# A change to a kernel

A Trainium2 kernel in Tile. Each change is traced through the code before it is run; then its result is given, and at the end why.

## The inputs

From the reference program:

~~~python
kernel_name = 'mk_recurrent_d1_jaxref_r8_95ae8a'
_drawn_inputs = setup_inputs
def setup_inputs(seed: int=0):
    np.random.seed(seed)
    _w = jnp.asarray
    def _L0_attn_setup():
        import jax, jax.numpy as jnp
        import numpy as np
        D_MODEL, N_HEADS, LATENT, ROPE = (512, 128, 64, 64)
        HEAD_DIM = D_MODEL // N_HEADS
        B, S = (2, 128)
        key = jax.random.key(seed)
        ks = jax.random.split(key, 9)
        def w(k, i, o):
            return jax.random.normal(k, (i, o), dtype=jnp.float32) * (1.0 / np.sqrt(i))
        return {'x': jax.random.normal(ks[0], (B, S, D_MODEL), dtype=jnp.float32), 'Wq_down': w(ks[1], D_MODEL, LATENT), 'Wq_up': w(ks[2], LATENT, N_HEADS * HEAD_DIM), 'Wq_rope': w(ks[3], D_MODEL, N_HEADS * ROPE), 'Wkv_down': w(ks[4], D_MODEL, LATENT), 'Wk_up': w(ks[5], LATENT, N_HEADS * HEAD_DIM), 'Wv_up': w(ks[6], LATENT, N_HEADS * HEAD_DIM), 'Wk_rope': w(ks[7], D_MODEL, ROPE), 'Wo': w(ks[8], N_HEADS * HEAD_DIM, D_MODEL)}
    _L0_attn_in = _L0_attn_setup()
    def _L0_ffn_setup():
        import jax, jax.numpy as jnp
        import numpy as np
        LORA_SCALING = 1.0 / 2.0
        def _qlora_linear(x, wq, A, B):
            w = jnp.tile(wq, (1, 4))
            base = x @ w.T
            lora = x @ A.T @ B.T
            return base + lora * LORA_SCALING
        key = jax.random.key(seed)
        ks = jax.random.split(key, 10)
        d, h, r = (512, 1376, 2)
        return {'x': jax.random.normal(ks[0], (16, 1, d), dtype=jnp.float32), 'w1q': jax.random.normal(ks[1], (h, d // 4), dtype=jnp.float32) * 0.02, 'a1': jax.random.normal(ks[2], (r, d), dtype=jnp.float32) * 0.02, 'b1': jax.random.normal(ks[3], (h, r), dtype=jnp.float32) * 0.02, 'w3q': jax.random.normal(ks[4], (h, d // 4), dtype=jnp.float32) * 0.02, 'a3': jax.random.normal(ks[5], (r, d), dtype=jnp.float32) * 0.02, 'b3': jax.random.normal(ks[6], (h, r), dtype=jnp.float32) * 0.02, 'w2q': jax.random.normal(ks[7], (d, h // 4), dtype=jnp.float32) * 0.02, 'a2': jax.random.normal(ks[8], (r, h), dtype=jnp.float32) * 0.02, 'b2': jax.random.normal(ks[9], (d, r), dtype=jnp.float32) * 0.02}
    _L0_ffn_in = _L0_ffn_setup()
    _d = {'L0_attn_x': _L0_attn_in['x'], 'L0_attn_Wq_down': _L0_attn_in['Wq_down'], 'L0_attn_Wq_up': _L0_attn_in['Wq_up'], 'L0_attn_Wq_rope': _L0_attn_in['Wq_rope'], 'L0_attn_Wkv_down': _L0_attn_in['Wkv_down'], 'L0_attn_Wk_up': _L0_attn_in['Wk_up'], 'L0_attn_Wv_up': _L0_attn_in['Wv_up'], 'L0_attn_Wk_rope': _L0_attn_in['Wk_rope'], 'L0_attn_Wo': _L0_attn_in['Wo'], 'L0_ffn_w1q': _L0_ffn_in['w1q'], 'L0_ffn_a1': _L0_ffn_in['a1'], 'L0_ffn_b1': _L0_ffn_in['b1'], 'L0_ffn_w3q': _L0_ffn_in['w3q'], 'L0_ffn_a3': _L0_ffn_in['a3'], 'L0_ffn_b3': _L0_ffn_in['b3'], 'L0_ffn_w2q': _L0_ffn_in['w2q'], 'L0_ffn_a2': _L0_ffn_in['a2'], 'L0_ffn_b2': _L0_ffn_in['b2']}
    _x0 = _d['L0_attn_x']
    _d['L0_attn_x'] = jax.random.normal(jax.random.fold_in(jax.random.key(seed), 1), (8, 256, 512), dtype=_x0.dtype)
    del _x0
    return _d
def setup_inputs(seed=0):
    import zlib
    import numpy as np
    out = dict(_drawn_inputs(seed))
    spreads = {}
    factors = {}
    for name, (base, spread) in spreads.items():
        noise = np.random.default_rng([zlib.crc32(name.encode()), seed]).standard_normal(out[name].shape)
        drawn = base * np.exp(spread * noise) if base else spread * noise
        out[name] = jnp.asarray(drawn.astype(out[name].dtype))
    for name, factor in factors.items():
        out[name] = (out[name] * factor).astype(out[name].dtype)
    return out
~~~

## The kernel

This version passes the check below.

~~~python
from contextlib import ExitStack
import concourse.bass as bass
import concourse.tile as tile
from concourse import mybir
from concourse.bass import ds
from concourse.masks import make_identity
from concourse._compat import with_exitstack
F32 = mybir.dt.float32
AF = mybir.ActivationFunctionType
ALU = mybir.AluOpType
AX = mybir.AxisListType
PSUM = bass.MemoryType.PSUM
P = 128
B, S, D = 8, 256, 512
NT = B * S
KT = D // P
H, HD, R, LAT = 128, 4, 64, 64
NG, NI = 8, 8
TB = 512
NTB = NT // TB
F = 1376
FQ = F // 4
CH = [(0, 128), (128, 128), (256, 88)]
EPS = 1e-5
QSCALE = float((HD + R) ** -0.5)
@with_exitstack
def mla_ffn_gate_kernel(
    ctx: ExitStack,
    tc: tile.TileContext,
    x: bass.AP,
    w_down: bass.AP,
    w_kr: bass.AP,
    w_up: bass.AP,
    w_v: bass.AP,
    w_rope: bass.AP,
    w_o: bass.AP,
    kmask: bass.AP,
    w1t: bass.AP,
    w3t: bass.AP,
    a13: bass.AP,
    b13: bass.AP,
    w2t: bass.AP,
    a2: bass.AP,
    b2: bass.AP,
    out: bass.AP,
):
    nc = tc.nc
    ctx.enter_context(tc.manual_schedule())
    def pool(name, bufs, stack=ctx, **kw):
        return stack.enter_context(tc.tile_pool(name=name, bufs=bufs, **kw))
    const = pool("const", 1)
    ident = const.tile([P, P], F32, name="ident")
    make_identity(nc, ident)
    wupq_sb = const.tile([P, 4, P], F32, name="wupq_sb")
    wupk_sb = const.tile([P, 4, P], F32, name="wupk_sb")
    wv_sb = const.tile([P, 4, P], F32, name="wv_sb")
    mask_sb = const.tile([P, 8], F32, name="mask_sb")
    sides_sb = const.tile([P, 2], F32, name="sides_sb")
    vpads = [const.tile([P, 8, 4, 32], F32, name=f"vpad{n}") for n in range(2)]
    dram = pool("dram", 1, space=bass.MemoryType.DRAM)
    xs_d = [dram.tile([P, 7, 2, S], F32, name=f"xs_d{n}") for n in range(NTB)]
    cs_d = [dram.tile([P, TB], F32, name=f"cs_d{n}") for n in range(NTB)]
    krs_d = [dram.tile([R, TB], F32, name=f"kr_d{n}") for n in range(NTB)]
    sums_d = [dram.tile([P, 4, 2, P], F32, name=f"sums_d{n}") for n in range(32)]
    gates_d = [dram.tile([P, D], F32, name=f"gate_d{n}") for n in range(NT // P)]
    actp = pool("act", 4)
    wp = pool("wrope", 2)
    qcp = pool("qc", 2)
    qrp = pool("qr", 4)
    vp = pool("v", 2)
    wsp = pool("wsum", 2)
    xsp = pool("xsum", 1)
    qtp = pool("qt", 1)
    ps_all = pool("ps", 8, space=PSUM)
    def bank(name):
        return ps_all.tile([P, 512], F32, tag="b", name=name)
    blocks = [(2 * p + e, sg) for p in range(B // 2) for sg in range(8) for e in range(2)]
    acts, qks, qcms, valls, vpad_of, qrs = {}, {}, {}, {}, {}, {}
    units = 4 * len(blocks) // 2
    ropes, wsums, xsums = {}, {}, {}
    def load_act(b):
        if b < B:
            acts[b] = actp.tile([P, 3, S], F32, tag="act", name=f"act_{b}")
            cols = ds(b % 2 * S, S)
            nc.sync.dma_start(out=acts[b][:, 0, :], in_=cs_d[b // 2][:, cols])
            kr = krs_d[b // 2].rearrange("(a i) s -> i a s", a=2)[:, :, cols]
            for r in range(4):
                nc.sync.dma_start(out=acts[b][32 * r : 32 * r + 32, 1:3, :], in_=kr)
    def load_rope(j):
        if j < units:
            t = wp.tile([P, KT, 4 * R], F32, tag="w", name=f"w_{j}")
            sg, u = j // 4 % 8, j % 4
            nc.sync.dma_start(out=t, in_=w_rope[sg, u // 2][:, :, ds(u % 2 * 4 * R, 4 * R)])
            ropes[j] = t
    def sum_w(j):
        if j < units:
            t = wsp.tile([P, 4, 2, P], F32, tag="ws", name=f"ws_{j}")
            if j < 32:
                q = lambda a, k: ropes[j][:, 2 * k : 2 * k + 2, a::2]
                nc.gpsimd.tensor_add(t[:, 0], q(1, 0), q(1, 1))
                nc.gpsimd.tensor_sub(t[:, 1], t[:, 0], q(0, 0))
                nc.gpsimd.tensor_sub(t[:, 2], q(0, 0), q(1, 0))
                nc.gpsimd.tensor_sub(t[:, 3], q(0, 1), t[:, 1])
                nc.sync.dma_start(out=sums_d[j], in_=t)
            else:
                nc.sync.dma_start(out=t, in_=sums_d[j % 32])
            wsums[j] = t
    def sum_x(p, xnT):
        q = lambda k, e: xnT[:, 2 * k : 2 * k + 2, ds(e * S, S)]
        for i, of in ((0, q(0, 0)), (1, q(1, 0)), (2, q(1, 1))):
            nc.sync.dma_start(out=xs_d[p][:, i], in_=of)
        t = {i: xsp.tile([P, 2, S], F32, tag=f"x{i}", name=f"xt{i}_{p}") for i in range(3, 7)}
        for i, one, two in (
            (3, q(0, 1), q(0, 0)),
            (4, q(1, 1), t[3]),
            (5, q(1, 1), q(0, 1)),
            (6, q(1, 0), t[4]),
        ):
            nc.gpsimd.tensor_sub(t[i], one, two)
            nc.sync.dma_start(out=xs_d[p][:, i], in_=t[i])
    def load_xs(p):
        if p < B // 2:
            xsums[p] = {}
            for i in (0, 4, 5, 3, 1, 6, 2):
                xsums[p][i] = xsp.tile([P, 2, S], F32, tag=f"x{i}", name=f"x{i}_{p}")
                nc.sync.dma_start(out=xsums[p][i], in_=xs_d[p][:, i])
    def product(bank_, w, x, first):
        for c in range(2):
            nc.tensor.matmul(
                bank_,
                w[:, c],
                x[:, c],
                start=first and c == 0,
                stop=c == 1,
                skip_group_check=True,
            )
    class Project:
        def __init__(self, j):
            self.j = j
            self.n, self.u = 2 * (j // 4), j % 4
            w, self.s = ropes[j], wsums[j]
            self.a = lambda a, k: w[:, 2 * k : 2 * k + 2, a::2]
            self.x = xsums[j // 32]
            if self.u == 0:
                for n in (self.n, self.n + 1):
                    qrs[n] = qrp.tile([P, 2, 8, 4, 32], F32, tag="qr", name=f"qr_{n}")
            self.banks = []
            self.e = [qtp.tile([P, S], F32, tag=f"e{i}", name=f"e{i}_{j}") for i in range(4)]
        def out(self, a, e):
            return qrs[self.n + e][:, a, :, self.u, :]
        def split(self, t):
            return t.rearrange("p (q i) -> p q i", i=32)
        def first(self):
            for i, (w, x) in enumerate(
                ((self.a(0, 0), 0), (self.s[:, 1], 4), (self.s[:, 2], 5), (self.s[:, 0], 3))
            ):
                self.banks.append(bank(f"q{i}_{self.j}")[:, 0:S])
                product(self.banks[i], w, self.x[x], True)
        def take(self, i):
            nc.scalar.copy(self.e[i], self.banks[i])
        def join(self):
            m1, m6, m7, m5 = self.e
            nc.gpsimd.tensor_add(m6, m6, m1)
            nc.gpsimd.tensor_add(m7, m7, m6)
            nc.gpsimd.tensor_add(self.out(1, 1), self.split(m7), self.split(m5))
        def second(self):
            for i, w, x in ((0, self.a(0, 1), 1), (2, self.a(1, 1), 6), (3, self.s[:, 3], 2)):
                product(self.banks[i], w, self.x[x], False)
            nc.scalar.copy(self.out(0, 0), self.split(self.banks[0]))
        def end(self):
            nc.vector.tensor_add(self.out(1, 0), self.split(self.e[1]), self.split(self.banks[2]))
            nc.vector.tensor_add(self.out(0, 1), self.split(self.e[1]), self.split(self.banks[3]))
        def all(self):
            self.first()
            for i in (0, 2, 3, 1):
                self.take(i)
            self.join()
            self.second()
            self.end()
    def prepare(b, g):
        qk = bank(f"qk_{b}_{g}")
        nc.tensor.matmul(qk[:, :S], wupq_sb[:, g, :], acts[b][:, 0, :], start=True, stop=True)
        nc.tensor.matmul(qk[:, S:], wupk_sb[:, g, :], acts[b][:, 0, :], start=True, stop=True)
        qc = qcp.tile([P, S], F32, tag="qc", name=f"qc_{b}_{g}", bufs=3)
        nc.scalar.copy(qc, qk[:, :S])
        kc = qcp.tile([P, S], F32, tag="kc", name=f"kc_{b}_{g}", bufs=3)
        nc.scalar.mul(kc, qk[:, S:], QSCALE)
        qks[b, g] = qc, kc
    def spread(n):
        b, sg = blocks[n]
        qcm = qcp.tile([P, 8, 4, 32], F32, tag="qcm", name=f"qcm_{n}")
        nc.gpsimd.tensor_mul(
            qcm,
            qks[b, sg // 2][0].rearrange("p (q i) -> p q i", i=32).unsqueeze(2).to_broadcast([P, 8, 4, 32]),
            mask_sb[:, ds(4 * (sg % 2), 4)].unsqueeze(1).unsqueeze(3).to_broadcast([P, 8, 4, 32]),
        )
        qcms[n] = qcm
    def values(b):
        vall = vp.tile([P, 8, 8, 4, HD], F32, tag="vall", name=f"vall_{b}")
        flat = vall.rearrange("p k s r d -> p (k s r d)")
        for half in range(2):
            ps = bank(f"vps_{b}_{half}")
            for k in range(4):
                for t in range(4):
                    nc.tensor.matmul(
                        ps[32 * t : 32 * t + 32, ds(k * P, P)],
                        acts[b][:, 0, ds((4 * half + k) * 32, 32)],
                        wv_sb[:, t, :],
                        start=True,
                        stop=True,
                    )
            nc.scalar.copy(flat[:, ds(half * 512, 512)], ps)
        valls[b] = vall
    def place_values(n):
        b, sg = blocks[n]
        vpad = vpads[sg % 2]
        for t in range(4):
            rows = slice(32 * t, 32 * t + 32)
            nc.gpsimd.tensor_copy(vpad[rows, :, :, 8 * t + 4 * (sg % 2) :][..., :4], valls[b][rows, :, sg])
        vpad_of[n] = vpad
    def first_phase(between):
        st = ExitStack()
        fw = pool("fw", 1, st)
        wdn_sb = fw.tile([P, KT, P], F32, name="wdn_sb")
        ck_sb = fw.tile([P, KT, P], F32, name="ck_sb")
        cks_sb = fw.tile([P, 1], F32, name="cks_sb")
        w1_sb = fw.tile([P, F], F32, name="w1_sb")
        w3_sb = fw.tile([P, F], F32, name="w3_sb")
        b13_sb = fw.tile([98, F], F32, name="b13_sb")
        w2_sb = fw.tile([P, 3, D], F32, name="w2_sb")
        a2_sb = fw.tile([P, 4, 3, 32], F32, name="a2_sb")
        f1 = pool("f1", 1, st)
        f2 = pool("f2", 2, st)
        xts, xns, xnT, xsum, mids = {}, {}, {}, {}, {}
        def load_x(tb):
            xts[tb] = []
            for n in range(4):
                t = f1.tile([P, D], F32, tag="xt", name=f"xt_{tb}_{n}", bufs=6)
                nc.sync.dma_start(out=t, in_=x[ds(tb * TB + n * P, P), :])
                xts[tb].append(t)
        load_x(0)
        with tc.tile_pool(name="ckr", bufs=1) as ckr:
            kr_raw = ckr.tile([P, KT, R], F32, name="kr_raw")
            a_raw = ckr.tile([P, KT, 34], F32, name="a_raw")
            nc.sync.dma_start(out=kr_raw, in_=w_kr.rearrange("(c p) m -> p c m", p=P)[:, :, 0:R])
            nc.sync.dma_start(out=a_raw, in_=a13.rearrange("(c p) m -> p c m", p=P))
            nc.gpsimd.memset(ck_sb, 0.0)
            nc.gpsimd.memset(cks_sb, QSCALE)
            kr_eo = kr_raw.rearrange("p c (h i a) -> p c h i a", h=2, a=2)
            for j in range(4):
                nc.gpsimd.memset(cks_sb[32 * j : 32 * j + 2], 0.5)
                nc.gpsimd.tensor_copy(
                    ck_sb[:, :, ds(32 * j, 2)], a_raw[:, :, ds(32 * (j % 2), 2)]
                )
                nc.gpsimd.tensor_copy(
                    ck_sb[:, :, ds(32 * j + 2, 16)], kr_eo[:, :, j % 2, :, j // 2]
                )
        nc.sync.dma_start(out=wdn_sb, in_=w_down.rearrange("(c p) m -> p c m", p=P))
        for n in range(2):
            for k in range(2):
                nc.sync.dma_start(
                    out=b13_sb[64 * n + 32 * k : 64 * n + 32 * k + 2, :],
                    in_=b13[32 * k : 32 * k + 2, :],
                )
        nc.sync.dma_start(out=w1_sb, in_=w1t)
        nc.sync.dma_start(out=w3_sb, in_=w3t)
        load_x(1)
        def norm(tb):
            mv = f2.tile([P, 4, 2], F32, tag="mv", name=f"mv_{tb}")
            for n in range(4):
                s6 = f2.tile([P, 6], F32, tag="st", name=f"st_{tb}_{n}")
                nc.vector.bn_stats(s6, xts[tb][n])
                nc.vector.bn_aggr(mv[:, n, :], s6)
            ve = f2.tile([P, 4], F32, tag="ve", name=f"ve_{tb}")
            nc.vector.tensor_scalar_add(ve, mv[:, :, 1], EPS)
            sq = f2.tile([P, 4], F32, tag="sq", name=f"sq_{tb}")
            nc.scalar.activation(sq, ve, AF.Sqrt)
            r0 = f2.tile([P, 4], F32, tag="r0", name=f"r0_{tb}")
            nc.vector.reciprocal(r0, sq)
            e = f2.tile([P, 4], F32, tag="e", name=f"e_{tb}")
            nc.vector.tensor_mul(e, r0, r0)
            nc.vector.tensor_mul(e, e, ve)
            nc.vector.tensor_scalar(e, e, -0.5, 1.5, ALU.mult, ALU.add)
            rstd = f2.tile([P, 4], F32, tag="rstd", name=f"rstd_{tb}")
            nc.vector.tensor_mul(rstd, r0, e)
            xns[tb] = []
            for n in range(4):
                xn = xts[tb][n]
                nc.vector.tensor_scalar(
                    xn, xn, mv[:, n, 0:1], rstd[:, n : n + 1], ALU.subtract, ALU.mult
                )
                xns[tb].append(xn)
        def turn(tb):
            a = f1.tile([P, KT, TB], F32, tag="act1", name=f"act1_{tb}")
            xnT[tb] = a
            for n in range(4):
                pt = bank(f"xpt_{tb}_{n}")
                for c in range(KT):
                    nc.tensor.transpose(pt[:, ds(c * P, P)], xns[tb][n][:, ds(c * P, P)], ident)
                pt = pt.rearrange("p (c s) -> p c s", c=KT)
                if n % 2 == 0:
                    nc.scalar.copy(a[:, 0:KT, ds(n * P, P)], pt)
                else:
                    nc.vector.tensor_copy(a[:, 0:KT, ds(n * P, P)], pt)
            xs = f2.tile([P, TB], F32, tag="xs", name=f"xs_{tb}")
            xs2 = f1.tile([P, TB], F32, tag="tmp", name=f"xs2_{tb}")
            nc.vector.tensor_add(xs, a[:, 0, :], a[:, 1, :])
            nc.gpsimd.tensor_add(xs2, a[:, 2, :], a[:, 3, :])
            nc.vector.tensor_add(xs, xs, xs2)
            xsum[tb] = xs
        def over_xn(tb, name, weights):
            ps = bank(f"{name}_{tb}")
            for c in range(KT):
                nc.tensor.matmul(
                    ps, weights[:, c, :], xnT[tb][:, c, :], start=(c == 0), stop=(c == KT - 1)
                )
            return ps
        def narrow(tb):
            mid = f2.tile([P, TB], F32, tag="mid", name=f"mid_{tb}")
            nc.vector.tensor_scalar_mul(mid, over_xn(tb, "pm", ck_sb), cks_sb[:, 0:1])
            mids[tb] = mid
            for j in range(4):
                nc.sync.dma_start(
                    out=krs_d[tb][ds(16 * j, 16), :], in_=mid[32 * j + 2 : 32 * j + 18, :]
                )
        def down(tb):
            c = f1.tile([P, TB], F32, tag="tmp", name=f"c_{tb}")
            nc.scalar.copy(c, over_xn(tb, "pp", wdn_sb))
            nc.sync.dma_start(out=cs_d[tb], in_=c)
            sum_x(tb, xnT[tb])
        sets, hTs, h4s, mid2ps = {}, {}, {}, {}
        def low(tb, u):
            n, qp = divmod(u, 2)
            off, rows = CH[n]
            sets[tb, u] = []
            for i in range(2):
                cols = ds((2 * qp + i) * FQ + off, rows)
                for k in range(2):
                    ps = bank(f"p{'xy'[k]}_{tb}_{u}_{i}")
                    r = slice(64 * i + 32 * k, 64 * i + 32 * k + 2)
                    nc.tensor.matmul(
                        ps[:rows, :], b13_sb[r, cols], mids[tb][r, :], start=True, stop=False
                    )
                    sets[tb, u].append(ps)
        def main(tb, u):
            n, qp = divmod(u, 2)
            off, rows = CH[n]
            if qp == 0:
                hTs[tb, n] = f2.tile([P, 4, TB], F32, tag="hT", name=f"hT_{tb}_{n}")
            for i in range(2):
                q = 2 * qp + i
                cols = ds(q * FQ + off, rows)
                px, py = sets[tb, u][2 * i : 2 * i + 2]
                nc.tensor.matmul(px[:rows, :], w1_sb[:, cols], xsum[tb], start=False, stop=True)
                nc.tensor.matmul(py[:rows, :], w3_sb[:, cols], xsum[tb], start=False, stop=True)
                gate = f2.tile([P, TB], F32, tag="gate", name=f"gate_{tb}_{u}_{i}")
                nc.scalar.activation(gate[:rows, :], px[:rows, :], AF.Silu)
                nc.vector.tensor_mul(hTs[tb, n][:rows, q, :], gate[:rows, :], py[:rows, :])
        def low_out(tb, n):
            off, rows = CH[n]
            h = hTs.pop((tb, n))
            if n == 0:
                mid2ps[tb] = bank(f"pm2_{tb}")
                h4s[tb] = f1.tile([P, 3, TB], F32, tag="h4", name=f"h4_{tb}")
            for q in range(4):
                nc.tensor.matmul(
                    mid2ps[tb][32 * q : 32 * q + 32, :],
                    a2_sb[:rows, q, n, :],
                    h[:rows, q, :],
                    start=(n == 0),
                    stop=(n == 2),
                )
            if n == 2:
                nc.gpsimd.memset(h4s[tb][64:96, n, :], 0.0)
            h4 = h4s[tb][:rows, n, :]
            h4b = f1.tile([P, TB], F32, tag="h4b", name=f"h4b_{tb}_{n}")
            nc.gpsimd.tensor_add(h4, h[:rows, 0, :], h[:rows, 1, :])
            nc.gpsimd.tensor_add(h4b[:rows], h[:rows, 2, :], h[:rows, 3, :])
            nc.gpsimd.tensor_add(h4, h4, h4b[:rows])
            if n == 2:
                m2 = mid2ps.pop(tb)
                to = h4s[tb][96:128, n, :]
                nc.scalar.mul(to, m2[0:32], 0.5)
                for q in range(1, 4):
                    nc.vector.scalar_tensor_tensor(
                        to, m2[32 * q : 32 * q + 32], 0.5, to, ALU.mult, ALU.add
                    )
        def gate_out(tb):
            for n in range(4):
                tt = ds(n * P, P)
                pf = bank(f"pf_{tb}_{n}")
                for k in range(3):
                    nc.tensor.matmul(
                        pf, h4s[tb][:, k, tt], w2_sb[:, k, :], start=(k == 0), stop=(k == 2)
                    )
                gs = f2.tile([P, D], F32, tag="gs", name=f"gs_{tb}_{n}")
                nc.scalar.activation(gs, pf, AF.Silu)
                nc.sync.dma_start(out=gates_d[4 * tb + n], in_=gs)
        norm(0)
        turn(0)
        narrow(0)
        between(0)
        for to, of in ((a2_sb, a2), (w2_sb, w2t), (w2_sb[96:98, 2, :], b2[0:2, :])):
            nc.sync.dma_start(out=to, in_=of)
        down(0)
        for tb in range(NTB):
            more = tb + 1 < NTB
            for u in range(6):
                low(tb, u)
                main(tb, u)
                if u in (2, 4):
                    low_out(tb, u // 2 - 1)
                if u == 1 and more:
                    norm(tb + 1)
                if u == 1 and tb + 2 < NTB:
                    load_x(tb + 2)
                if tb == NTB - 2 and u == 1:
                    between(1)
                if not more:
                    between(u + 2)
            if more:
                turn(tb + 1)
                low_out(tb, 2)
                narrow(tb + 1)
                down(tb + 1)
            else:
                low_out(tb, 2)
            gate_out(tb)
        between(8)
        st.close()
    def set_up():
        raw = qrp.tile([P, 2, 8, 4, 32], F32, tag="qr", name="raw")
        raw = raw.rearrange("p a q u i -> p (a q u i)")
        up_raw, v_raw = raw[:, 0 : 8 * P], raw[:, 8 * P : 8 * P + H * HD]
        nc.sync.dma_start(out=up_raw, in_=w_up.rearrange("l g m -> l (g m)"))
        nc.sync.dma_start(out=v_raw[64:128, :], in_=w_v)
        for t in range(4):
            nc.sync.dma_start(out=mask_sb[32 * t : 32 * t + 32, :], in_=kmask[0:32, :])
        nc.gpsimd.memset(wupq_sb[64:128], 0.0)
        nc.gpsimd.memset(wupk_sb[0:64], 0.0)
        nc.gpsimd.memset(wv_sb[0:64], 0.0)
        up = up_raw.rearrange(
            "l (g h u z j i d) -> l g h u z j i d", g=4, h=2, u=2, z=2, i=2, d=HD
        )
        vr = v_raw.rearrange("l (s u j i d) -> l s u j i d", s=8, u=2, i=2, d=HD)
        for r in range(4):
            for h in range(2):
                to = slice(32 * r + 16 * h, 32 * r + 16 * h + 16)
                of = up[:, :, h, r % 2, 0, :, r // 2, :]
                for w_sb, rows in ((wupq_sb, slice(0, 64)), (wupk_sb, slice(64, 128))):
                    nc.gpsimd.tensor_copy(
                        w_sb[rows, :, to].rearrange("l g (j d) -> l g j d", d=HD), of[rows]
                    )
            for t in range(4):
                nc.gpsimd.tensor_copy(
                    wv_sb[64:128, t, :].rearrange("l (s r d) -> l s r d", s=8, d=HD)[:, :, r],
                    vr[64:128, :, r % 2, t, r // 2, :],
                )
        nc.vector.tensor_reduce(
            sides_sb, mask_sb.rearrange("p (n e) -> p e n", e=2), AX.X, ALU.add
        )
        for n, v in enumerate(vpads):
            nc.gpsimd.memset(v, 0.0)
            for t in range(4):
                nc.gpsimd.memset(v[32 * t : 32 * t + 32, :, :, 8 * t + 4 - 4 * n :][..., :4], 1.0)
    def between(step):
        if step == 0:
            set_up()
        elif step == 1:
            load_act(0)
            load_act(1)
            for j in range(2):
                load_rope(j)
        elif step == 2:
            load_xs(0)
            for j in range(2):
                sum_w(j)
            prepare(0, 0)
            prepare(1, 0)
            spread(0)
        elif step == 3:
            values(0)
            values(1)
            place_values(0)
        elif step < 8:
            Project(step - 4).all()
            load_rope(step - 2)
            if step < 6:
                sum_w(step - 2)
        else:
            sum_w(4)
            sum_w(5)
            load_act(2)
            load_act(3)
    first_phase(between)
    w2p = pool("wo", 1)
    wo_sb = w2p.tile([P, KT, D], F32, name="wo_sb")
    wo = w_o.rearrange("(c e u t i d) m -> e u t i d c m", e=2, u=2, t=4, i=2, d=HD)
    for r in range(4):
        for t in range(4):
            for e in range(2):
                p = 32 * r + 8 * t + 4 * e
                nc.sync.dma_start(out=wo_sb[p : p + 4], in_=wo[e, r % 2, t, r // 2])
    prp = pool("pr", 6)
    tp = pool("pt", 3)
    smp = pool("sm", 2)
    op = pool("out", 2)
    scs, nmxs, prs, pts, accs, outT = {}, {}, {}, {}, {}, {}
    def score(n, f):
        b, sg = blocks[n]
        qcm, qr, kc, a = qcms[n], qrs[n], qks[b, sg // 2][1], acts[b]
        sc = [bank(f"sc_{n}_{f}_{r}").rearrange("p (h k) -> p h k", h=2) for r in range(4)]
        for part in range(3):
            for h in range(2):
                q = 2 * f + h
                for r in range(4):
                    rows = slice(32 * r, 32 * r + 32)
                    if part == 0:
                        lhs, rhs = qcm[rows, q], kc[rows, :]
                    else:
                        lhs, rhs = qr[rows, part - 1, q], a[rows, part, :]
                    nc.tensor.matmul(
                        sc[r][:, h, :],
                        lhs.rearrange("p t i -> p (t i)"),
                        rhs,
                        start=(part == 0 and h == 0),
                        stop=(part == 2),
                        skip_group_check=True,
                    )
        scs[n, f] = sc
    def maxima(n, f):
        nmx = smp.tile([P, 4, 2], F32, tag="nmx", name=f"nmx_{n}_{f}")
        for r in range(4):
            nc.vector.tensor_reduce(nmx[:, r, :], scs[n, f][r], AX.X, ALU.max, negate=True)
        nmxs[n, f] = nmx
    def exponentials(n, f, r):
        p = prp.tile([P, 2, S], F32, tag="pr", name=f"pr_{n}_{f}_{r}")
        for h in range(2):
            nc.scalar.activation(
                p[:, h, :], scs[n, f][r][:, h, :], AF.Exp, bias=nmxs[n, f][:, r, h : h + 1]
            )
        prs[n, f, r] = p
    def transpose(n, f, r):
        if f % 2 == 0:
            pts[n, f // 2, r] = tp.tile([P, 8, 4, 32], F32, tag=f"pt{r}", name=f"pt_{n}_{f}_{r}")
        nc.vector.transpose(
            pts[n, f // 2, r].rearrange("p k q i -> p q k i")[:, ds(2 * (f % 2), 2)],
            prs.pop((n, f, r)).rearrange("p h (k j) -> p h k j", j=32),
        )
    avs = {}
    def weigh(n, half):
        vpad = vpad_of[n]
        if half == 0:
            avs[n] = bank(f"av_{n}")
        av = avs[n]
        pt = [pts.pop((n, half, r)) for r in range(4)]
        for k in range(8):
            for r in range(4):
                nc.tensor.matmul(
                    av[32 * r : 32 * r + 32, ds(half * P, P)],
                    vpad[:, k, r, :],
                    pt[r][:, k].rearrange("p q i -> p (q i)"),
                    start=(k == 0),
                    stop=(k == 7),
                    skip_group_check=True,
                )
    def gather(n, cols=ds(0, S)):
        b, sg = blocks[n]
        if n not in accs:
            accs[n] = [
                smp.tile([P, S], F32, tag=f"acc{what}{sg % 2}{b % 2}", name=f"acc{what}_{n}", bufs=1)
                for what in range(2)
            ]
        for what in (1, 0):
            side = (sg + what) % 2
            nc.scalar.activation(
                accs[n][what][:, cols], avs[n][:, cols], AF.Copy, scale=sides_sb[:, side : side + 1]
            )
        if sg % 2:
            for what in (1, 0):
                one, two = accs[n - 2][what][:, cols], accs[n][what][:, cols]
                nc.gpsimd.tensor_add(one, one, two)
    def normalize(n, cols=ds(0, S)):
        b, sg = blocks[n]
        x, y = accs[n - 2]
        if sg == 1 and b not in outT:
            outT[b] = op.tile([P, 4, S], F32, tag="outT", name=f"outT_{b}", bufs=3)
        if n not in recs:
            recs[n] = smp.tile([P, S], F32, tag="rec", name=f"rec_{n}", bufs=1)
        rec = recs[n][:, cols]
        nc.vector.stream_shuffle(rec, y[:, cols], [i ^ 4 for i in range(32)])
        nc.vector.reciprocal(rec, rec)
        nc.vector.scalar_tensor_tensor(
            outT[b][:, sg // 2, cols], x[:, cols], 1.0, rec, ALU.mult, ALU.mult
        )
    recs = {}
    gxs = {}
    def load_out(b, n, spare=False):
        g, xr = (
            prp.tile([P, D], F32, tag="pr", name=f"{what}_{b}_{n}")
            if spare
            else op.tile([P, D], F32, tag=what, name=f"{what}_{b}_{n}", bufs=1)
            for what in ("g", "xr")
        )
        nc.sync.dma_start(out=g, in_=gates_d[2 * b + n])
        nc.sync.dma_start(out=xr, in_=x[ds(b * S + n * P, P), :])
        gxs[b, n] = g, xr
    pos = {}
    def put(b, n, chunks):
        if (b, n) not in pos:
            pos[b, n] = bank(f"po_{b}_{n}")
        for c in chunks:
            nc.tensor.matmul(
                pos[b, n],
                outT[b][:, c, ds(n * P, P)],
                wo_sb[:, c, :],
                start=(c == 0),
                stop=(c == KT - 1),
            )
    def give(b, n):
        g, xr = gxs.pop((b, n))
        nc.vector.tensor_mul(g, pos[b, n], g)
        nc.gpsimd.tensor_add(g, g, xr)
        nc.sync.dma_start(out=out[ds(b * S + n * P, P), :], in_=g)
    def finish(b, n):
        put(b, n, range(KT))
        give(b, n)
    last = len(blocks) - 1
    outs = {}
    for p in range(B // 2 - 1):
        for i in range(4):
            outs[16 * p + 17 + i] = 2 * p + i // 2, i % 2
    outs[last - 1] = outs.pop(16 * (B // 2 - 2) + 20)
    for n, (b, sg) in enumerate(blocks):
        for half in range(2):
            one, two = 2 * half, 2 * half + 1
            j = 2 * n + half + 4
            if half and n in outs:
                load_out(*outs[n])
            score(n, one)
            score(n, two)
            maxima(n, one)
            maxima(n, two)
            for r in range(4):
                exponentials(n, one, r)
            if j < units:
                pj = Project(j)
                pj.first()
                for r, i in enumerate((0, 2, 3, 1)):
                    exponentials(n, two, r)
                    pj.take(i)
                pj.join()
                pj.second()
            else:
                for r in range(4):
                    exponentials(n, two, r)
            for r in range(4):
                transpose(n, one, r)
            for r in range(2):
                transpose(n, two, r)
            if j < units:
                pj.end()
            for r in range(2, 4):
                transpose(n, two, r)
            if j < units and j % 32 == 31:
                load_xs(j // 32 + 1)
            if j + 2 < 32:
                sum_w(j + 1 if j + 1 >= 6 else units)
            load_rope(j + 2)
            if j + 2 >= 32:
                if j + 2 == 32:
                    sum_w(j + 1)
                sum_w(j + 2)
            if half == 0:
                if n + 2 <= last and blocks[n + 2][1] % 2 == 0:
                    prepare(blocks[n + 2][0], blocks[n + 2][1] // 2)
                if n < last:
                    spread(n + 1)
                if n >= 2 and blocks[n - 2][1] % 2:
                    normalize(n - 2)
                if n >= 1:
                    weigh(n - 1, 0)
                    weigh(n - 1, 1)
                    gather(n - 1)
                    place_values(n)
                if (sg == 7 and b % 2) or (sg == 0 and b and b % 2 == 0):
                    if b + 1 < B:
                        values(b + 1)
                if sg == 2 and b >= 2:
                    load_act(b + 2)
            elif n in outs:
                finish(*outs[n])
    early, late = ds(0, P), ds(P, P)
    weigh(last, 0)
    gather(last, early)
    for b in (B - 2, B - 1):
        for i in range(2):
            put(b, i, range(KT - 1))
    weigh(last, 1)
    gather(last, late)
    load_out(B - 2, 0)
    load_out(B - 2, 1, True)
    load_out(B - 1, 0, True)
    load_out(B - 1, 1, True)
    normalize(last - 1)
    normalize(last, early)
    put(B - 2, 0, [KT - 1])
    put(B - 2, 1, [KT - 1])
    put(B - 1, 0, [KT - 1])
    give(B - 2, 0)
    give(B - 2, 1)
    normalize(last, late)
    put(B - 1, 1, [KT - 1])
    give(B - 1, 0)
    give(B - 1, 1)
def _layouts(i):
    import numpy as np
    f = np.float32
    a = {k[3:]: np.asarray(v, f) for k, v in i.items()}
    def upper(w):
        o = np.zeros((LAT, NG, 2, 64), f)
        o[..., :32] = w.reshape(LAT, NG, 2, 32)
        return o.reshape(LAT, NG, P)
    rope = a["attn_Wq_rope"].reshape(KT, P, NG, 2, 2, 4, R)
    rope = rope.transpose(2, 4, 1, 0, 5, 3, 6).reshape(NG, 2, P, KT, 512)
    kmask = np.zeros((2, 64, NI), f)
    for n in range(NI):
        kmask[:, HD * n : HD * n + HD, n] = 1.0
    a13 = np.zeros((D, 34), f)
    a13[:, 0:2], a13[:, 32:34] = a["ffn_a1"].T, a["ffn_a3"].T
    b13 = np.zeros((34, F), f)
    b13[0:2], b13[32:34] = a["ffn_b1"].T, a["ffn_b3"].T
    w2 = np.zeros((3 * P, D), f)
    w2[:FQ] = a["ffn_w2q"].T
    a2 = np.zeros((4, 3 * P, 32), f)
    a2[:, :FQ, 0:2] = a["ffn_a2"].T.reshape(4, FQ, 2)
    b2 = np.zeros((4, 32, D), f)
    b2[:, 0:2] = a["ffn_b2"].T
    return {
        "x": a["attn_x"].reshape(NT, D),
        "w_down": np.concatenate([a["attn_Wq_down"], a["attn_Wkv_down"]], axis=1),
        "w_kr": np.concatenate([a["attn_Wk_rope"], a["attn_Wk_rope"]], axis=1),
        "w_up": np.concatenate([upper(a["attn_Wq_up"]), upper(a["attn_Wk_up"])], axis=0),
        "w_v": a["attn_Wv_up"],
        "w_rope": rope,
        "w_o": a["attn_Wo"],
        "kmask": kmask.reshape(P, NI),
        "w1t": a["ffn_w1q"].T,
        "w3t": a["ffn_w3q"].T,
        "a13": a13,
        "b13": b13,
        "w2t": w2.reshape(3, P, D).transpose(1, 0, 2),
        "a2": a2.reshape(4, 3, P, 32).transpose(2, 0, 1, 3),
        "b2": b2.reshape(P, D),
    }
def kernel(**inputs):
    import numpy as _np
    import concourse.bacc as _bacc
    import concourse.tile as _tile
    from concourse.bass_utils import run_bass_kernel_spmd as _run
    nc = _bacc.Bacc("TRN2", target_bir_lowering=False, num_devices=1)
    arrays, args = {}, []
    for name, a in _layouts(inputs).items():
        a = _np.ascontiguousarray(a)
        arrays[f"in_{name}_dram"] = a
        args.append(nc.dram_tensor(f"in_{name}_dram", a.shape, F32, kind="ExternalInput").ap())
    args.append(nc.dram_tensor("out_0_dram", (NT, D), F32, kind="ExternalOutput").ap())
    with _tile.TileContext(nc) as tc:
        mla_ffn_gate_kernel(tc, *args)
    r = _run(nc, [arrays], core_ids=[0])
    return r.results[0]["out_0_dram"].reshape(B, S, D)
~~~

## The check

Each version is built for the chip and then run in the instruction-level simulator with its race detector on. The run must end, and the outputs must be finite and agree with the reference within bounds. A version can fail by a data race, a semaphore race, a deadlock, NaN or inf, wrong values, a read of memory that it has not written, or a refusal by the build. The simulator fills memory that was never written with NaN and refuses most reads of bytes that still belong to an earlier tile. Tile gives a tile its slot at its first write; tiles of one tag take their slots in the order in which the code first writes them, while other ready work may be reordered; a deadlock over slots is found when the kernel is built. The race detector takes semaphore waits and drains, with what follows from them, as order. Queue order serves between TensorE's matmuls and transposes, except in the row-tile case below; on another engine it does not order a compute instruction's write after an earlier compute instruction's read, whatever the distance. It also counts as data races, when nothing orders them, two engines on one PSUM bank and 32-partition quadrant, reads included; two matmuls from different row tiles of one tiling mode into one bank and quadrant; and two Pool instructions in which different Q7 cores both read or both write the same 16 partitions, the cores being counted from each operand's start partition. A wait on an engine's compute instruction covers its earlier compute instructions. Most reads of SBUF or PSUM bytes last written under another tensor's name are refused, padding included.

## Change 1, to the kernel above

~~~diff
--- before.py
+++ after.py
@@ -21,6 +21,7 @@
 F = 1376
 FQ = F // 4
 CH = [(0, 128), (128, 128), (256, 88)]
+NCH = 11
 EPS = 1e-5
 QSCALE = float((HD + R) ** -0.5)
 @with_exitstack
@@ -124,16 +125,13 @@
             for i in (0, 4, 5, 3, 1, 6, 2):
                 xsums[p][i] = xsp.tile([P, 2, S], F32, tag=f"x{i}", name=f"x{i}_{p}")
                 nc.sync.dma_start(out=xsums[p][i], in_=xs_d[p][:, i])
+    def on_columns(to, w, x, start, stop):
+        for t in range(4):
+            tile_ = slice(32 * t, 32 * t + 32)
+            nc.tensor.matmul(to[tile_], w[:, tile_], x, start=start, stop=stop, skip_group_check=True)
     def product(bank_, w, x, first):
         for c in range(2):
-            nc.tensor.matmul(
-                bank_,
-                w[:, c],
-                x[:, c],
-                start=first and c == 0,
-                stop=c == 1,
-                skip_group_check=True,
-            )
+            on_columns(bank_, w[:, c], x[:, c], first and c == 0, c == 1)
     class Project:
         def __init__(self, j):
             self.j = j
@@ -179,8 +177,8 @@
             self.end()
     def prepare(b, g):
         qk = bank(f"qk_{b}_{g}")
-        nc.tensor.matmul(qk[:, :S], wupq_sb[:, g, :], acts[b][:, 0, :], start=True, stop=True)
-        nc.tensor.matmul(qk[:, S:], wupk_sb[:, g, :], acts[b][:, 0, :], start=True, stop=True)
+        on_columns(qk[:, :S], wupq_sb[:, g, :], acts[b][:, 0, :], True, True)
+        on_columns(qk[:, S:], wupk_sb[:, g, :], acts[b][:, 0, :], True, True)
         qc = qcp.tile([P, S], F32, tag="qc", name=f"qc_{b}_{g}", bufs=3)
         nc.scalar.copy(qc, qk[:, :S])
         kc = qcp.tile([P, S], F32, tag="kc", name=f"kc_{b}_{g}", bufs=3)
@@ -224,9 +222,9 @@
         wdn_sb = fw.tile([P, KT, P], F32, name="wdn_sb")
         ck_sb = fw.tile([P, KT, P], F32, name="ck_sb")
         cks_sb = fw.tile([P, 1], F32, name="cks_sb")
-        w1_sb = fw.tile([P, F], F32, name="w1_sb")
-        w3_sb = fw.tile([P, F], F32, name="w3_sb")
-        b13_sb = fw.tile([98, F], F32, name="b13_sb")
+        w1_sb = fw.tile([P, NCH, P], F32, name="w1_sb")
+        w3_sb = fw.tile([P, NCH, P], F32, name="w3_sb")
+        b13_sb = fw.tile([98, NCH, P], F32, name="b13_sb")
         w2_sb = fw.tile([P, 3, D], F32, name="w2_sb")
         a2_sb = fw.tile([P, 4, 3, 32], F32, name="a2_sb")
         f1 = pool("f1", 1, st)
@@ -238,6 +236,20 @@
                 t = f1.tile([P, D], F32, tag="xt", name=f"xt_{tb}_{n}", bufs=6)
                 nc.sync.dma_start(out=t, in_=x[ds(tb * TB + n * P, P), :])
                 xts[tb].append(t)
+        def load_chunks(to, of):
+            of = of.rearrange("p (q f) -> p q f", q=4)
+            nc.sync.dma_start(
+                out=to[:, 0:8].rearrange("p (q n) m -> p q (n m)", q=4), in_=of[:, :, 0:256]
+            )
+            nc.sync.dma_start(out=to[:, 8:11, 0:88], in_=of[:, 0:3, 256:344])
+            nc.sync.dma_start(
+                out=to[:, 8:10, 96:128],
+                in_=of[:, 3, 256:320].rearrange("p (m i) -> p m i", m=2),
+            )
+            nc.sync.dma_start(out=to[:, 10, 96:120], in_=of[:, 3, 320:344])
+        for t in (w1_sb, w3_sb, b13_sb):
+            nc.gpsimd.memset(t[:, 8:11, 88:96], 0.0)
+            nc.gpsimd.memset(t[:, 10, 120:128], 0.0)
         load_x(0)
         with tc.tile_pool(name="ckr", bufs=1) as ckr:
             kr_raw = ckr.tile([P, KT, R], F32, name="kr_raw")
@@ -258,12 +270,11 @@
         nc.sync.dma_start(out=wdn_sb, in_=w_down.rearrange("(c p) m -> p c m", p=P))
         for n in range(2):
             for k in range(2):
-                nc.sync.dma_start(
-                    out=b13_sb[64 * n + 32 * k : 64 * n + 32 * k + 2, :],
-                    in_=b13[32 * k : 32 * k + 2, :],
+                load_chunks(
+                    b13_sb[64 * n + 32 * k : 64 * n + 32 * k + 2], b13[32 * k : 32 * k + 2, :]
                 )
-        nc.sync.dma_start(out=w1_sb, in_=w1t)
-        nc.sync.dma_start(out=w3_sb, in_=w3t)
+        load_chunks(w1_sb, w1t)
+        load_chunks(w3_sb, w3t)
         load_x(1)
         def norm(tb):
             mv = f2.tile([P, 4, 2], F32, tag="mv", name=f"mv_{tb}")
@@ -311,9 +322,7 @@
         def over_xn(tb, name, weights):
             ps = bank(f"{name}_{tb}")
             for c in range(KT):
-                nc.tensor.matmul(
-                    ps, weights[:, c, :], xnT[tb][:, c, :], start=(c == 0), stop=(c == KT - 1)
-                )
+                on_columns(ps, weights[:, c, :], xnT[tb][:, c, :], c == 0, c == KT - 1)
             return ps
         def narrow(tb):
             mid = f2.tile([P, TB], F32, tag="mid", name=f"mid_{tb}")
@@ -327,41 +336,53 @@
             c = f1.tile([P, TB], F32, tag="tmp", name=f"c_{tb}")
             nc.scalar.copy(c, over_xn(tb, "pp", wdn_sb))
             nc.sync.dma_start(out=cs_d[tb], in_=c)
-            sum_x(tb, xnT[tb])
         sets, hTs, h4s, mid2ps = {}, {}, {}, {}
+        def pair(u):
+            return [2 * (i % 4) + i // 4 if i < 8 else i for i in range(2 * u, min(2 * u + 2, NCH))]
         def low(tb, u):
-            n, qp = divmod(u, 2)
-            off, rows = CH[n]
             sets[tb, u] = []
-            for i in range(2):
-                cols = ds((2 * qp + i) * FQ + off, rows)
+            for i, c in enumerate(pair(u)):
                 for k in range(2):
                     ps = bank(f"p{'xy'[k]}_{tb}_{u}_{i}")
                     r = slice(64 * i + 32 * k, 64 * i + 32 * k + 2)
-                    nc.tensor.matmul(
-                        ps[:rows, :], b13_sb[r, cols], mids[tb][r, :], start=True, stop=False
-                    )
+                    nc.tensor.matmul(ps, b13_sb[r, c], mids[tb][r, :], start=True, stop=False)
                     sets[tb, u].append(ps)
         def main(tb, u):
-            n, qp = divmod(u, 2)
-            off, rows = CH[n]
-            if qp == 0:
+            n = u // 2
+            if u % 2 == 0:
                 hTs[tb, n] = f2.tile([P, 4, TB], F32, tag="hT", name=f"hT_{tb}_{n}")
-            for i in range(2):
-                q = 2 * qp + i
-                cols = ds(q * FQ + off, rows)
+            h = hTs[tb, n]
+            for i, c in enumerate(pair(u)):
                 px, py = sets[tb, u][2 * i : 2 * i + 2]
-                nc.tensor.matmul(px[:rows, :], w1_sb[:, cols], xsum[tb], start=False, stop=True)
-                nc.tensor.matmul(py[:rows, :], w3_sb[:, cols], xsum[tb], start=False, stop=True)
+                on_columns(px, w1_sb[:, c], xsum[tb], False, True)
+                on_columns(py, w3_sb[:, c], xsum[tb], False, True)
                 gate = f2.tile([P, TB], F32, tag="gate", name=f"gate_{tb}_{u}_{i}")
-                nc.scalar.activation(gate[:rows, :], px[:rows, :], AF.Silu)
-                nc.vector.tensor_mul(hTs[tb, n][:rows, q, :], gate[:rows, :], py[:rows, :])
+                nc.scalar.activation(gate, px, AF.Silu)
+                if c < 8:
+                    nc.vector.tensor_mul(h[:, c // 2, :], gate, py)
+                else:
+                    m = c - 8
+                    nc.vector.tensor_mul(h[0:96, m, :], gate[0:96], py[0:96])
+                    nc.vector.tensor_mul(
+                        h[32 * m : 32 * m + 32, 3, :], gate[96:128], py[96:128]
+                    )
+        def fold(tb, n):
+            rows = CH[n][1]
+            h = hTs[tb, n]
+            if n == 0:
+                h4s[tb] = f1.tile([P, 3, TB], F32, tag="h4", name=f"h4_{tb}")
+            if n == 2:
+                nc.gpsimd.memset(h4s[tb][64:96, n, :], 0.0)
+            h4 = h4s[tb][:rows, n, :]
+            h4b = f1.tile([P, TB], F32, tag="h4b", name=f"h4b_{tb}_{n}")
+            nc.gpsimd.tensor_add(h4, h[:rows, 0, :], h[:rows, 1, :])
+            nc.gpsimd.tensor_add(h4b[:rows], h[:rows, 2, :], h[:rows, 3, :])
+            nc.gpsimd.tensor_add(h4, h4, h4b[:rows])
         def low_out(tb, n):
-            off, rows = CH[n]
+            rows = CH[n][1]
             h = hTs.pop((tb, n))
             if n == 0:
                 mid2ps[tb] = bank(f"pm2_{tb}")
-                h4s[tb] = f1.tile([P, 3, TB], F32, tag="h4", name=f"h4_{tb}")
             for q in range(4):
                 nc.tensor.matmul(
                     mid2ps[tb][32 * q : 32 * q + 32, :],
@@ -371,13 +392,6 @@
                     stop=(n == 2),
                 )
             if n == 2:
-                nc.gpsimd.memset(h4s[tb][64:96, n, :], 0.0)
-            h4 = h4s[tb][:rows, n, :]
-            h4b = f1.tile([P, TB], F32, tag="h4b", name=f"h4b_{tb}_{n}")
-            nc.gpsimd.tensor_add(h4, h[:rows, 0, :], h[:rows, 1, :])
-            nc.gpsimd.tensor_add(h4b[:rows], h[:rows, 2, :], h[:rows, 3, :])
-            nc.gpsimd.tensor_add(h4, h4, h4b[:rows])
-            if n == 2:
                 m2 = mid2ps.pop(tb)
                 to = h4s[tb][96:128, n, :]
                 nc.scalar.mul(to, m2[0:32], 0.5)
@@ -386,16 +400,20 @@
                         to, m2[32 * q : 32 * q + 32], 0.5, to, ALU.mult, ALU.add
                     )
         def gate_out(tb):
+            pfs = [bank(f"pf_{tb}_{n}") for n in range(4)]
+            for ks in ((0, 1), (2,)):
+                for n in range(4):
+                    for k in ks:
+                        on_columns(
+                            pfs[n], h4s[tb][:, k, ds(n * P, P)], w2_sb[:, k, :], k == 0, k == 2
+                        )
             for n in range(4):
-                tt = ds(n * P, P)
-                pf = bank(f"pf_{tb}_{n}")
-                for k in range(3):
-                    nc.tensor.matmul(
-                        pf, h4s[tb][:, k, tt], w2_sb[:, k, :], start=(k == 0), stop=(k == 2)
-                    )
                 gs = f2.tile([P, D], F32, tag="gs", name=f"gs_{tb}_{n}")
-                nc.scalar.activation(gs, pf, AF.Silu)
+                nc.scalar.activation(gs, pfs[n], AF.Silu)
                 nc.sync.dma_start(out=gates_d[4 * tb + n], in_=gs)
+        idle = bank("idle")
+        for n in range(16):
+            nc.tensor.transpose(idle[:, ds(n % 4 * P, P)], ident, ident)
         norm(0)
         turn(0)
         narrow(0)
@@ -409,13 +427,18 @@
                 low(tb, u)
                 main(tb, u)
                 if u in (2, 4):
+                    fold(tb, u // 2 - 1)
                     low_out(tb, u // 2 - 1)
                 if u == 1 and more:
                     norm(tb + 1)
+                if u == 2:
+                    sum_x(tb, xnT[tb])
                 if u == 1 and tb + 2 < NTB:
                     load_x(tb + 2)
                 if tb == NTB - 2 and u == 1:
                     between(1)
+                if u == 5:
+                    fold(tb, 2)
                 if not more:
                     between(u + 2)
             if more:
@@ -426,6 +449,7 @@
             else:
                 low_out(tb, 2)
             gate_out(tb)
+        nc.scalar.activation(cks_sb, cks_sb, AF.Exp)
         between(8)
         st.close()
     def set_up():
@@ -610,17 +634,13 @@
         if (b, n) not in pos:
             pos[b, n] = bank(f"po_{b}_{n}")
         for c in chunks:
-            nc.tensor.matmul(
-                pos[b, n],
-                outT[b][:, c, ds(n * P, P)],
-                wo_sb[:, c, :],
-                start=(c == 0),
-                stop=(c == KT - 1),
+            on_columns(
+                pos[b, n], outT[b][:, c, ds(n * P, P)], wo_sb[:, c, :], c == 0, c == KT - 1
             )
-    def give(b, n):
+    def give(b, n, engine=nc.gpsimd):
         g, xr = gxs.pop((b, n))
         nc.vector.tensor_mul(g, pos[b, n], g)
-        nc.gpsimd.tensor_add(g, g, xr)
+        engine.tensor_add(g, g, xr)
         nc.sync.dma_start(out=out[ds(b * S + n * P, P), :], in_=g)
     def finish(b, n):
         put(b, n, range(KT))
@@ -654,6 +674,8 @@
             else:
                 for r in range(4):
                     exponentials(n, two, r)
+            if n == last - 1 and half:
+                finish(*outs[n])
             for r in range(4):
                 transpose(n, one, r)
             for r in range(2):
@@ -688,14 +710,13 @@
                         values(b + 1)
                 if sg == 2 and b >= 2:
                     load_act(b + 2)
-            elif n in outs:
+            elif n in outs and n != last - 1:
                 finish(*outs[n])
     early, late = ds(0, P), ds(P, P)
     weigh(last, 0)
     gather(last, early)
-    for b in (B - 2, B - 1):
-        for i in range(2):
-            put(b, i, range(KT - 1))
+    for i in range(2):
+        put(B - 2, i, range(KT - 1))
     weigh(last, 1)
     gather(last, late)
     load_out(B - 2, 0)
@@ -704,15 +725,15 @@
     load_out(B - 1, 1, True)
     normalize(last - 1)
     normalize(last, early)
-    put(B - 2, 0, [KT - 1])
-    put(B - 2, 1, [KT - 1])
+    normalize(last, late)
+    put(B - 1, 0, range(KT - 1))
+    for i in range(2):
+        put(B - 2, i, [KT - 1])
     put(B - 1, 0, [KT - 1])
-    give(B - 2, 0)
-    give(B - 2, 1)
-    normalize(last, late)
-    put(B - 1, 1, [KT - 1])
-    give(B - 1, 0)
-    give(B - 1, 1)
+    put(B - 1, 1, range(KT))
+    for b in (B - 2, B - 1):
+        for i in range(2):
+            give(b, i, nc.vector if (b, i) == (B - 1, 1) else nc.gpsimd)
 def _layouts(i):
     import numpy as np
     f = np.float32
~~~

### Trace

1. Inventory, in diff order.
- `NCH = 11`: a constant.
- `on_columns`: one matmul becomes four of 32 columns, each on its own PSUM quadrant. It is used in `product`, `prepare`, `over_xn`, `main`, `gate_out` and `put`.
- `w1_sb`, `w3_sb`, `b13_sb`: shape becomes 11 chunks of 128, with `load_chunks` and memsets of the gaps.
- `down`: loses `sum_x(tb, xnT[tb])`.
- `pair`, `low`, `main`: new chunk order. Chunks 8 to 10 carry quarter 3's tail in columns 96 on.
- `fold`: split out of `low_out`. It creates `h4s` and runs the Pool sums.
- `gate_out`: four banks are open at once.
- `idle`: one bank, 16 transposes.
- Main loop of `first_phase`: `fold` calls, and `sum_x` at `u == 2`. Pool tags x3 to x6 are touched.
- An `Exp` on `cks_sb` before `between(8)`.
- `give` gets an engine argument, `finish` for `last - 1` moves earlier, and the tail of `put`/`normalize`/`give` is reordered.

2. Do the four column matmuls keep accumulation right? For `product`, c=0 has start on each quadrant and c=1 adds on the same quadrant. The Trainium skill's PSUM page says `first_mm` clears only the bank on the quadrants written, so tile t=1 does not clear t=0's bits. In `prepare`, the second half starts after the first half is complete. Bits are cleared there but data stays, and nothing adds to the first half afterwards. K is 128 in each call, so all four share the full row extent and differ only in columns. `low` writes all 128 rows of `ps` with `start=True` from a K=2 row tile, and `main` then adds with K=128, a different tiling mode from the 32-row one. Closed as to the sums.

3. Are all weight bytes written? Chunks 0..7 come from `to[:, 0:8]` with c = 2q+n, 256 columns per quarter. Chunks 8, 9, 10 get 0:88 by DMA and 88:96 by memset. Chunks 8 and 9 get 96:128 from quarter 3 columns 256..319. Chunk 10 gets 96:120 from 320..343, and 120:128 by memset. Every column is covered. `b13_sb` has 98 partitions, its two-partition rows start at 0, 32, 64, 96, and `low` reads exactly those.

4. `pair` by hand: u=0 gives [0,2], u=1 [4,6], u=2 [1,3], u=3 [5,7], u=4 [8,9], u=5 [10]. `main` at u=0 writes `h[:, 0]` and `h[:, 1]`, at u=1 `h[:, 2]` and `h[:, 3]`, all for n=0. At u=2,3 the odd chunks fill n=1. At u=4,5, m=0,1,2 writes `h[0:96, m]` and `h[32m:32m+32, 3]`, giving quarter 3 rows 0..95. `fold` and `low_out` read rows 0:88. The layout agrees. The vector product takes `gate[96:128]` from SBUF and `py[96:128]` from PSUM, so there is only one PSUM tensor and one SBUF tensor; this is legal.

5. Space in the first phase, in bytes per partition. Outer pools: const about 14896, act 12288, wrope 8192, qc 14336, qr 32768, v 8192, wsum 8192, xsum 14336, qt 4096, together 117296. fw: 2048+2048+32+3·5632+6144+1536 = 28704. f1: 12288+8192+2048+6144+2048 = 30720. f2: 2·(16384+224) = 33216. ckr: 1568. The total is 211504, against 224 KiB less 16 KiB, about 208 KiB. It fits. The second phase's pools are not altered.

6. Does `fold` precede its users? At u=2 `fold(tb, 0)` creates `h4s` before `low_out(tb, 0)`, and at u=5 `fold(tb, 2)` comes before `low_out(tb, 2)`, which pops `hTs`. `gate_out` reads `h4s` after both. Its four banks need the earlier ones evacuated by work already issued, and `mid2ps` is popped and read before it. No cycle here.

7. Now the moved `sum_x`. Does it still meet free slots in `xsp`? That pool has `bufs=1`, and `sum_x` makes `xsp.tile(..., tag=f"x{i}")` for i=3..6, the same tags that `load_xs` uses. Formerly `down(3)` ran at the end of tb=2, ahead of every `load_xs`. Now:
- tb=0, u=2: `sum_x(0)` takes x3..x6, and its last uses are Pool subtractions and DMAs to `xs_d[0]`.
- tb=1 and tb=2: the same, each after the previous one's release.
- tb=3: `more` is False, so at u=0 `between(2)` runs `load_xs(0)`. Tiles `x3_0`..`x6_0` take the only slot of each tag.
- tb=3, u=2: `sum_x(tb, xnT[tb])` runs, unconditionally, before `between(4)`. `xt3_3` is first written by `nc.gpsimd.tensor_sub(t[i], one, two)` and needs the slot of `x3_0`.

8. When is `x3_0` released? `self.x = xsums[j // 32]`, so `xsums[0]` is read by `Project(j)` for j=0..31. `Project(0).all()` is in `between(4)`, after `sum_x(3)` in the code, and Project 31 is in the main loop at n=13, half 1 (2·13+1+4 = 31). The slot therefore waits for matmuls issued much later.

9. Can those matmuls run with `xt3_3` waiting? The code is under `tc.manual_schedule()`, and Pool's queue is in order. Behind the blocked subtraction stand `join` of Project 0 and `sum_w(2)`, both `nc.gpsimd`. The `e` tags have one buffer, so Project 1's `take` needs Project 0's `join`. Projects 2 on need `wsums` from Pool. Project 31 cannot be reached: Pool waits on PE, PE waits on Pool.

10. Would reordering of ready work save it? `xnT[3]` is an `f1` tile, and `sum_x(3)` must read it before it is released. `st.close()` gives that memory to the `wo`, `pr`, `pt` and later pools: the second phase totals about 212592 bytes, so it must reuse the first phase's bytes. The loop holding Projects 4..31 needs those tiles, so act1_3 has to be released before Project 31, while `sum_x(3)` needs Project 31 done. `load_xs(1)` is also later in tag order than `xt3_3`. The cycle remains.

11. Remaining places. `idle` is written only by PE and has no reader, so it frees when its transposes finish. `Exp` on `cks_sb` follows all four `narrow` calls. `give` on the vector engine adds two SBUF tiles. For n = last-1, `load_out` precedes `finish` in the same half. In the tail, `put(B - 1, 1, range(KT))` comes after both `normalize(last, ...)` calls. None gives an earlier fault.

12. Weighing. One fault is certain on every schedule: the single-slot tags x3..x6 are held by `load_xs(0)` at tb=3, u=0, and `sum_x(3)` asks for them at u=2, ahead of all their readers. It is a slot deadlock, expected to be found when the kernel is built, before any data question arises. No illegal operand or shape was found that would stop the build sooner. The forecast is deadlock.

Verdict before the run: it deadlocks (chance of passing: 3 in 100).

### Result

The version deadlocked.

~~~text
DeadlockException: Deadlock detected!
Tile xt3_3_1840 (needed by I-1844, InstTensorTensor from kernel.py::120) is waiting for a slot of tag 'x3' of pool 'xsum' (bufs=1); all of that tag's slots are held by x3_0_1640.
Tile q0_1_1970 (needed by I-1971, InstMatmult from kernel.py::131) is waiting for a slot of tag 'b' of pool 'ps' (bufs=8); all of that tag's slots are held by pm2_3_1832, px_3_3_0_1936, px_3_3_1_1940, py_3_3_0_1938, py_3_3_1_1942, q0_0_1858, q2_0_1876, q3_0_1885.
If the tiles on a line above must be live at the same time, raise bufs= for their tag or give some of them another tag.
  line 789, in kernel: with _tile.TileContext(nc) as tc:
~~~

## Why change 1 failed

Another version passed the same check. Against the failing version:

~~~diff
--- before.py
+++ after.py
@@ -345,7 +345,9 @@
                 for k in range(2):
                     ps = bank(f"p{'xy'[k]}_{tb}_{u}_{i}")
                     r = slice(64 * i + 32 * k, 64 * i + 32 * k + 2)
-                    nc.tensor.matmul(ps, b13_sb[r, c], mids[tb][r, :], start=True, stop=False)
+                    nc.tensor.matmul(
+                        ps, b13_sb[r, c], mids[tb][r], start=True, stop=False, skip_group_check=True
+                    )
                     sets[tb, u].append(ps)
         def main(tb, u):
             n = u // 2
@@ -431,7 +433,7 @@
                     low_out(tb, u // 2 - 1)
                 if u == 1 and more:
                     norm(tb + 1)
-                if u == 2:
+                if u == (2 if more else 0):
                     sum_x(tb, xnT[tb])
                 if u == 1 and tb + 2 < NTB:
                     load_x(tb + 2)
~~~

Pool `xsum` has one slot per tag, and `sum_x` (`xt3`..`xt6`) and `load_xs` (`x3_0`..`x6_0`) share tags x3 to x6. In the last round, tb=3, `between(u + 2)` at u=0 is `between(2)`, which runs `load_xs(0)`. Two trips later `if u == 2:` runs `sum_x(3)`. Its first subtraction, the message's InstTensorTensor for `xt3_3`, waits for the slot held by `x3_0`. That tile is read through `xsums[j // 32]` up to Project 31 in the main loop. Pool work needed on the way, such as Project 0's `join` and `sum_w(2)`, is written after the subtraction, so the ring closes.

The second line follows from it: TensorE stands at `q0_1` with eight banks held by `pm2_3`, four `px`/`py` tiles of u=3 and three banks of Project 0. `pm2_3` is live until `low_out(3, 2)` in any case. That the blocked Pool keeps the other seven from being released is likely; the message prints only the holders.

The deciding rule, slots given in code order at first write, comes from the check's text; the message confirms the holder.

The kernel before change 1 was protected because `down(3)` called `sum_x(3)` at the end of tb=2. The repair's `if u == (2 if more else 0):` puts `sum_x(3)` at u=0, and that line stands before `between(2)`. Its tiles are taken and freed before `load_xs(0)`. This is a cure.

On a chip. The build stops while the instructions are being ordered, so no program exists and nothing reaches a chip.

The trace in hindsight. Steps 7 to 9 decided it: `load_xs(0)` at u=0, `sum_x(3)` at u=2, and readers up to Project 31 (2·13+1+4 = 31). The first-phase sum recounts to 211504 on the trace's own entries. The second, for which the trace prints no entries, comes to 212592 from its 117296 for the outer pools plus 95296 for the second phase's pools in the code.

Step 9 names the `e` tags as what holds Project 1. The printed stop is earlier, at its first bank `q0_1`; the statement about the tags still holds in the code.

The result settles the doubt of step 10, whether reordering could save it. It leaves steps 2 to 4 untested in the failing version. The passing version keeps that column code but adds `skip_group_check=True` to the matmul in `low`. That flag has no part in the slot deadlock, and whether the check would have failed without it is not shown.

To carry over. When a producer that takes tiles from a one-buffer tag is moved later in a loop, list every other user of that tag. Check on the last trip, where branches differ, that no long-lived tile of the tag is written first with its last reader after the moved call.
